# A change to a kernel

A Trainium2 kernel in raw Bass. Each change is traced through the code before it is run; then its result is given, and at the end why.

## The inputs

From the reference program:

~~~python
kernel_name = 'mk_macaron_d1_jaxref_r8_0d8d45'
~~~

The reference program's inputs, by name, type and shape:

~~~text
L0_attn_x: float32 [2, 1024, 128]
L0_attn_Wq: float32 [128, 128]
L0_attn_Wk: float32 [128, 128]
L0_attn_Wv: float32 [128, 128]
L0_ffn_Wqkv: float32 [6, 128, 3072]
L0_ffn_q_scale: float32 [6, 64]
L0_ffn_k_scale: float32 [6, 64]
L0_ffn_Wo: float32 [6, 1024, 128]
L0_ffn_ln_g: float32 [6, 128]
L0_ffn_ln_b: float32 [6, 128]
L0_ffn_W1: float32 [6, 128, 682]
L0_ffn_b1: float32 [6, 682]
L0_ffn_W2: float32 [6, 341, 128]
L0_ffn_b2: float32 [6, 128]
~~~

## The kernel

This version passes the check below. Parts that the changes do not touch are left out, as marked.

~~~python
import math
from contextlib import ExitStack
import numpy as np
import concourse.bass as bass
from concourse import mybir
F32 = mybir.dt.float32
BF16 = mybir.dt.bfloat16
I32 = mybir.dt.int32
ALU = mybir.AluOpType
ACT = mybir.ActivationFunctionType
AX = mybir.AxisListType
P = 128
SEQS, SEQ = 2, 1024
TPS = SEQ // P
TILES = SEQS * TPS
LAYERS = 6
HEADS, DH, WIN = 16, 64, 32
INNER = HEADS * DH
GH = 4
GROUPS = HEADS // GH
PAIRS = HEADS // 2
GW = GH * DH
SPAN = WIN + P
UNROLL = 2 * GROUPS
ITERS = TILES // 2
SLOTS = TILES * GROUPS
HID = 341
HCH = [(0, 128), (128, 128), (256, HID - 256)]
CT = 4
CHUNKS = TILES // CT
LAG_T, LAG_S, LAG_EXP, LAG_PT, LAG_AV, LAG_WO = 3, 4, 5, 6, 7, 8
LAG_TAIL = 5
NEG = -1.0e30
MAGIC = 0x5F3759DF
NEWTON = 3
RN_STEPS = 3 + 3 * NEWTON
NORM = 1.0 / math.sqrt(128.0)
def build(nc, x, wq, wk, wv, wqkv, qk_rows, qk_swap_rows, wo, ln_g, ln_b, w1, b1, w2, b2,
          rope_cos, rope_sin, ident, masks, out):
    with ExitStack() as ctx:
        def sb(name, shape, dt=F32):
            return ctx.enter_context(nc.sbuf_tensor(name, shape, dt))
        def ps(name):
            return ctx.enter_context(nc.psum_tensor(name, [P, 512], F32))
        def sem(name):
            return ctx.enter_context(nc.semaphore(name))
        X = sb("X", [P, TILES, P])
        XO = sb("XO", [P, TILES, P])
        XSA = sb("XSA", [P, TILES + 1, P])
        XSF = sb("XSF", [P, TILES + 1, P])
        IDF = sb("IDF", [P, P])
        IDB = sb("IDB", [P, P], BF16)
        MRAW = sb("MRAW", [P, 2, SPAN])
        MASK = sb("MASK", [P, ITERS, 2, SPAN], BF16)
        MASKO = sb("MASKO", [P, 2, SPAN], BF16)
        ROPEC = sb("ROPEC", [P, TPS, P])
        ROPES = sb("ROPES", [P, TPS, P])
        TABC = sb("TABC", [P, TPS, P])
        TABS = sb("TABS", [P, TPS, P])
        QKSC = sb("QKSC", [P, LAYERS, P])
        QKSW = sb("QKSW", [P, LAYERS, P])
        LNG = sb("LNG", [P, LAYERS])
        LNB = sb("LNB", [P, LAYERS])
        B1 = sb("B1", [P, 3, LAYERS, 2])
        B2 = sb("B2", [P, LAYERS, P])
        WQKV = sb("WQKV", [P, GROUPS, 3 * GW])
        WO = sb("WO", [P, PAIRS, P])
        W1 = sb("W1", [P, 2 * HID])
        W2 = sb("W2", [P, 3, P])
        WA = sb("WA", [P, 3, P])
        WAT = sb("WAT", [P, 3, P])
        KEEP = sb("KEEP", [P, ITERS])
        CARRY = sb("CARRY", [P, ITERS, DH])
        LVEC = sb("LVEC", [P, 2])
        BVEC = sb("BVEC", [P, 3, 2])
        B2L = sb("B2L", [P, P])
        XST = sb("XST", [P, 2, P])
        XT = sb("XT", [P, 2, P])
        SQ = sb("SQ", [P, 2, 2 * GW])
        SS = sb("SS", [P, 2, 2 * GH])
        SSC = sb("SSC", [P, 2, 2 * GH])
        HALF = sb("HALF", [P, 2, 2 * GH], I32)
        SEED = sb("SEED", [P, 2, 2 * GH])
        NT = sb("NT", [P, 2 * GH])
        RN = sb("RN", [P, UNROLL, 2 * GH])
        QKC = sb("QKC", [P, 2, 2 * GW])
        QKS = sb("QKS", [P, 2, 2 * GW])
        QKR = sb("QKR", [P, 4, 2 * GW])
        QT = sb("QT", [P, 2, 2, P])
        KT = sb("KT", [P, PAIRS, WIN + 2 * P])
        V = sb("V", [P, 2, INNER])
        VP = sb("VP", [WIN, 2, INNER])
        MX = sb("MX", [P, 2, GH])
        BIAS = sb("BIAS", [P, 2, GH])
        SUM = sb("SUM", [P, 2, GH])
        RSUM = sb("RSUM", [P, 2, GH])
        PR = sb("PR", [P, 4, GH, SPAN])
        PT = sb("PT", [P, 2, GH, P])
        PTP = sb("PTP", [WIN, 2, GH, WIN])
        OT = sb("OT", [P, 2, 2, P])
        ST = sb("ST", [P, TILES, 6])
        MV = sb("MV", [P, TILES, 2])
        LV = sb("LV", [P, TILES])
        LH = sb("LH", [P, TILES], I32)
        LT = sb("LT", [P, TILES])
        RSTD = sb("RSTD", [P, TILES])
        XN = sb("XN", [P, 2, CT, P])
        XNT = sb("XNT", [P, 2, CT * P])
        GL = sb("GL", [P, 3, CT * P])
        HT = sb("HT", [P, 2, 3, CT * P])
        YB = sb("YB", [P, 2, CT, P])
        GXT = TABC
        GQT = XNT[:, :, :].rearrange("p a b -> p (a b)")
        GKT = YB[:, :, :, :].rearrange("p a b c -> p (a b c)")
        GV = XN[:, :, :, :].rearrange("p a b c -> p (a b) c")
        GX = TABS
        GP = V
        GPT = HT[:, :, :, :].rearrange("p a b c -> p (a b c)")[:, 0:2 * SEQ].rearrange("p (a b) -> p a b", a=2)
        GMX = sb("GMX", [P, 2])
        GSUM = sb("GSUM", [P, 2])
        GRS = sb("GRS", [P, 2])
        QKP, VPS, TPS_, SA, SB_, PTPS, AVP, WOP = [ps(n) for n in ("b_qk", "b_v", "b_t", "b_sa", "b_sb", "b_pt", "b_av", "b_wo")]
        SP2 = [SA, SB_]
        XNP, YP = QKP, WOP
        GATE, LIN = [VPS, TPS_, SA], [SB_, PTPS, AVP]
# ... lines 126 to 129 left out
        wqkv_in = sem("wqkv_in")
        ffw_in = sem("ffw_in")
        lvec_ready = sem("lvec_ready")
        tab_ready = sem("tab_ready")
        qk_done = sem("qk_done"); qkv_done = sem("qkv_done"); rotT_done = sem("rotT_done"); scores_done = sem("scores_done")
        probsT_done = sem("probsT_done"); av_done = sem("av_done"); wo_done = sem("wo_done")
        squared = sem("squared"); v_ready = sem("v_ready"); qkT_ready = sem("qkT_ready")
        exp_done = sem("exp_done"); outT_ready = sem("outT_ready")
        rotprod_done = sem("rotprod_done"); summed = sem("summed"); rn_step = sem("rn_step"); max_done = sem("max_done"); bias_ready = sem("bias_ready")
        recip_done = sem("recip_done"); probs_ready = sem("probs_ready"); prevT_ready = sem("prevT_ready")
        probsT_ready = sem("probsT_ready"); vtail_ready = sem("vtail_ready")
        rot_added = sem("rot_added"); rot_ready = sem("rot_ready")
        xs_staged = sem("xs_staged"); xT_done = sem("xT_done"); xT_ready = sem("xT_ready")
        x_tile = sem("x_tile")
        shift_f = [sem(f"shift_f{i}") for i in range(2)]
        x_chunk = sem("x_chunk"); xn_ready = sem("xn_ready"); xnT_done = sem("xnT_done"); xnT_ready = sem("xnT_ready")
        y_done = sem("y_done"); yb_ready = sem("yb_ready")
        shift_a = [sem(f"shift_a{i}") for i in range(2)]
# ... lines 148 to 157 left out
        N_CONST = 13
        def tile_of(p, j):
            return p * 2 + j // GROUPS
        def slot_loop(e, L, half, slots):
            slots(L, half, e.snap(L * ITERS), 0, True, False)
            with e.Fori(1, ITERS) as p:
                slots(L, half, e.snap(L * ITERS + p), p, False, False)
            slots(L, half, e.snap(L * ITERS + ITERS), ITERS, False, True)
        def active(j, lag, first, last):
            return not (first and j < lag) and not (last and j >= lag)
        @block.sync
        def _(sp):
            sp.dma_start(XO[:, :, :], x.rearrange("b (t p) d -> p (b t) d", p=P)).then_inc(const_in, 16)
            sp.dma_start(IDF[:, :], ident).then_inc(const_in, 16)
            sp.dma_start(MRAW[:, :, :], masks).then_inc(const_in, 16)
            sp.dma_start(ROPEC[:, :, :], rope_cos).then_inc(const_in, 16)
# ... lines 174 to 180 left out
            for k, (lo, n) in enumerate(HCH):
                sp.dma_start(B1[0:n, k, :, :], b1[lo:lo + n]).then_inc(const_in, 16)
            def load_attention_weights(layer):
                src = wqkv[bass.ds(layer, 1), :, :].rearrange("a e n -> (a e) n")
                for part in range(3):
                    sp.dma_start(WQKV[:, :, part * GW:(part + 1) * GW],
                                 src[:, part * INNER:(part + 1) * INNER].rearrange("e (g c) -> e g c", g=GROUPS)).then_inc(wqkv_in, 16)
                sp.dma_start(WO[:, :, :], wo[bass.ds(layer, 1), :, :].rearrange("a (q p) n -> p (a q) n", p=P)).then_inc(wqkv_in, 16)
            def plain_wait():
                sp.wait_ge(const_in, 16 * (N_CONST + 3))
# ... lines 191 to 193 left out
            def shift_chunk(c, seen):
                sp.wait_ge(x_chunk, seen)
                plain_wait()
                t = c * CT
                sp.dma_start(XSA[1:P, t:t + CT, DH:P], X[0:P - 1, t:t + CT, DH:P]).then_inc(shift_a[c % 2], 16)
                n = CT - 1 if (t + CT) % TPS == 0 else CT
                sp.dma_start(XSA[0:1, t + 1:t + 1 + n, DH:P], X[P - 1:P, t:t + n, DH:P]).then_inc(shift_a[c % 2], 16)
            for half in range(2):
                for c in range(CHUNKS):
                    n = half * (LAYERS + 1) * CHUNKS + c
                    shift_chunk(c, n + 1)
                with sp.Fori(0, LAYERS) as l:
                    L = half * LAYERS + l
                    sp.wait_ge(x_chunk, sp.snap((half * (LAYERS + 1) + 1 + l) * CHUNKS))
                    plain_wait()
                    sp.dma_start(W1[:, :], w1[bass.ds(l, 1), :, :].rearrange("a e n -> (a e) n")).then_inc(ffw_in, 16)
                    w2l = w2[bass.ds(l, 1), :, :].rearrange("a h n -> (a h) n")
                    sp.dma_start(W2[:, 0:2, :], w2l[0:2 * P, :].rearrange("(k p) n -> p k n", p=P)).then_inc(ffw_in, 16)
                    sp.dma_start(W2[0:HID - 2 * P, 2, :], w2l[2 * P:HID, :]).then_inc(ffw_in, 16)
                    with sp.Fori(0, ITERS) as p:
                        for jt in range(2):
                            t = p * 2 + jt
                            sp.wait_ge(x_tile, sp.snap(L * TILES + p * 2 + jt + 2))
                            plain_wait()
                            sp.dma_start(XSF[1:P, bass.ds(t, 1), DH:P], X[0:P - 1, bass.ds(t, 1), DH:P]).then_inc(shift_f[jt], 16)
                            last_row = X[P - 1:P, bass.ds(t, 1), DH:P] if jt == 0 else CARRY[P - 1:P, bass.ds(p, 1), :]
                            sp.dma_start(XSF[0:1, bass.ds(t + 1, 1), DH:P], last_row).then_inc(shift_f[jt], 16)
                    sp.wait_ge(wo_done, sp.snap(L * SLOTS + SLOTS + 1))
                    plain_wait()
# ... lines 223 to 228 left out
            for c in range(2):
                sp.wait_ge(shift_a[c], 16 * CHUNKS * 2 * (LAYERS + 1))
            sp.wait_ge(wqkv_in, 64 * (2 * LAYERS + 1))
            sp.wait_ge(out_done, 16)
        @block.gpsimd
        def _(pool):
            pool.memset(B1[:, :, :, :], 0.0).then_inc(b1_cleared, 1)
            pool.memset(KEEP[:, :], 1.0).then_inc(const_ready, 1)
            pool.memset(XSA[:, :, :], 0.0).then_inc(const_ready, 1)
            pool.memset(XSF[:, :, :], 0.0).then_inc(const_ready, 1)
            pool.memset(KT[:, :, :], 0.0).then_inc(const_ready, 1)
            pool.memset(VP[:, :, :], 0.0).then_inc(const_ready, 1)
            pool.wait_ge(const_ready, 1)
            pool.memset(KEEP[:, TPS // 2 - 1:ITERS:TPS // 2], 0.0).then_inc(const_ready, 1)
            pool.wait_ge(const_in, 16 * (N_CONST + 3))
            pool.wait_ge(const_ready, 6)
            def slots(L, half, U, p, first, last):
                S, T = pool.snap(U * UNROLL), pool.snap(U * 2)
                for j in range(UNROLL):
                    if not last:
                        pool.wait_ge(rotprod_done, S + j + 1)
                        if not (first and j < 4):
                            pool.wait_ge(rotT_done, S + (j - 3))
                        pool.tensor_tensor(QKR[:, j % 4, :], QKC[:, j % 2, :], QKS[:, j % 2, :], ALU.add).then_inc(rot_added, 1)
                    if active(j, LAG_EXP, first, last):
                        s = j - LAG_EXP
                        pool.wait_ge(recip_done, S + (s + 1))
                        pr = PR[:, s % 4, :, :]
                        pool.tensor_tensor(pr, pr, RSUM[:, s % 2, :].unsqueeze(2).to_broadcast([P, GH, SPAN]), ALU.mult).then_inc(probs_ready, 1)
                    if active(j, 1, first, last):
                        s = j - 1
                        pool.wait_ge(rn_step, pool.snap(S * RN_STEPS + (s + 1) * RN_STEPS))
                        pool.wait_ge(rot_added, S + (s + 1))
                        kk = QKR[:, s % 4, GW:].rearrange("p (h d) -> p h d", h=GH)
                        pool.tensor_tensor(kk, kk, RN[:, s % UNROLL, GH:].unsqueeze(2).to_broadcast([P, GH, DH]), ALU.mult).then_inc(rot_ready, 1)
            for half in range(2):
                with pool.Fori(0, LAYERS) as l:
                    L = half * LAYERS + l
                    if half == 1:
                        pool.wait_ge(outer_done, 2)
                    for tab, rope, sc in ((TABC, ROPEC, QKSC), (TABS, ROPES, QKSW)):
                        pool.tensor_tensor(tab[:, :, :], rope[:, :, :], sc[:, bass.ds(l, 1), :].to_broadcast([P, TPS, P]), ALU.mult).then_inc(tab_ready, 1)
                    slot_loop(pool, L, half, slots)
        @block.tensor
        def _(pe):
# ... lines 274 to 277 left out
            def to_features(L, c):
                pe.wait_ge(xn_ready, pe.snap(L * CHUNKS + (c + 1)))
                if c:
                    pe.wait_ge(xnT_ready, pe.snap(L * CHUNKS + c))
                for i in range(CT):
                    t = nc.tensor.transpose(XNP[:, i * P:(i + 1) * P], XN[:, c % 2, i, :], IDF[:, :])
                t.then_inc(xnT_done, 1)
            def first_tile(count):
                pe.wait_ge(xs_staged, count)
                nc.tensor.transpose(VPS[:, 256:384], XST[:, 0, :], IDF[:, :]).then_inc(xT_done, 1)
            def slots(L, half, U, p, first, last):
                S, T = pe.snap(U * UNROLL), pe.snap(U * 2)
                S2 = pe.snap(S * 2)
                XB = pe.snap(T + L + half)
                for j in range(UNROLL):
                    b = j % 2
                    g, par = j % GROUPS, j // GROUPS
                    if not last:
                        if g == 0:
                            pe.wait_ge(xT_ready, XB + par + 1)
                        if not (first and j < 1):
                            pe.wait_ge(rotprod_done, S + j)
                        mm(QKP[:, :], XT[:, par, :], WQKV[:, g, 0:2 * GW], start=True, stop=True).then_inc(qk_done, 1)
                        if not (first and j < 1):
                            pe.wait_ge(v_ready, S + j)
                        mm(VPS[:, 0:GW], XT[:, par, :], WQKV[:, g, 2 * GW:], start=True, stop=True).then_inc(qkv_done, 1)
                    if active(j, LAG_AV, first, last):
                        s = j - LAG_AV
                        q, sg, spar = s % 2, s % GROUPS, (s // GROUPS) % 2
                        pe.wait_ge(probsT_ready, S + (s + 1))
                        pe.wait_ge(prevT_ready, S + (s + 1))
                        for i in range(GH):
                            hh, pr = i % 2, i // 2
                            col = sg * GW + i * DH
                            mm(AVP[DH * hh:DH * hh + DH, pr * P:(pr + 1) * P], V[:, spar, col:col + DH], PT[:, q, hh * 2 + pr, :],
# ... lines 313 to 316 left out
                            last_av = mm(AVP[DH * hh:DH * hh + DH, pr * P:pr * P + WIN], VP[0:WIN, spar, col:col + DH], PTP[0:WIN, q, hh * 2 + pr, :],
                                         start=False, stop=True, skip_group_check=True)
                        last_av.then_inc(av_done, 1)
                    if active(j, LAG_PT, first, last):
                        s = j - LAG_PT
                        pe.wait_ge(probs_ready, S + (s + 1))
                        for i in range(GH):
                            last_pt = nc.tensor.transpose(PTPS[:, i * P:(i + 1) * P], PR[:, s % 4, i, WIN:SPAN], IDF[:, :])
                        last_pt.then_inc(probsT_done, 1)
                    if g == GROUPS - 1 and not last:
                        pe.wait_ge(xs_staged, XB + par + 2)
                        pe.wait_ge(v_ready, S + j + 1)
                        nc.tensor.transpose(VPS[:, 256:384], XST[:, 1 - par, :], IDF[:, :]).then_inc(xT_done, 1)
                    if active(j, LAG_T, first, last):
                        s = j - LAG_T
                        pe.wait_ge(rot_ready, S + (s + 1))
# ... lines 333 to 368 left out
            def ffn(L, half):
                C, C3 = pe.snap(L * CHUNKS), pe.snap(L * (3 * CHUNKS))
                pe.wait_ge(ffw_in, pe.snap(L * 48 + 48))
                def up(c):
                    pe.wait_ge(xnT_ready, C + (c + 1))
                    for k, (lo, n) in enumerate(HCH):
                        if c:
                            pe.wait_ge(hT_ready, C3 + (3 * (c - 1) + k + 1))
                        mm(GATE[k][0:n, :], W1[:, HID + lo:HID + lo + n], XNT[:, c % 2, :], start=True, stop=True)
                        mm(LIN[k][0:n, :], W1[:, lo:lo + n], XNT[:, c % 2, :], start=True, stop=True).then_inc(w1_done, 1)
                def down(c):
                    pe.wait_ge(hT_ready, C3 + (3 * c + 3))
                    if c:
                        pe.wait_ge(yb_ready, C + c)
                    for i in range(CT):
                        for k, (lo, n) in enumerate(HCH):
                            y = mm(YP[:, i * P:(i + 1) * P], HT[0:n, c % 2, k, i * P:(i + 1) * P], W2[0:n, k, :],
                                   start=(k == 0), stop=(k == 2))
                    y.then_inc(y_done, 1)
                for c in range(CHUNKS):
                    up(c)
                    if c + 1 < CHUNKS:
                        to_features(L, c + 1)
                    if c:
                        down(c - 1)
                pe.wait_ge(hT_ready, C3 + (3 * CHUNKS - 2))
                first_tile(pe.snap(L * (TILES + 1) + (TILES + 2 + half)))
                down(CHUNKS - 1)
            def global_attention():
# ... lines 398 to 401 left out
                with pe.Fori(0, SEQS) as q:
                    G = pe.snap(q * TPS)
# ... lines 404 to 415 left out
                    def scores(i):
                        for n in range(2):
                            t = mm([[SA, SB_], [QKP, VPS]][i % 2][n][:, :], GQT[:, i * P:(i + 1) * P], GKT[:, n * 512:(n + 1) * 512], start=True, stop=True)
                        t.then_inc(g_s, 1)
# ... lines 420 to 438 left out
            for half in range(2):
# ... lines 440 to 442 left out
                first_tile(half * (LAYERS * (TILES + 1) + 1) + 1)
                with pe.Fori(0, LAYERS) as l:
                    L = half * LAYERS + l
                    pe.wait_ge(wqkv_in, pe.snap(L * 64 + 64))
                    slot_loop(pe, L, half, slots)
                    ffn(L, half)
        @block.scalar
        def _(act):
            A = nc.scalar.activation
            act.wait_ge(const_ready, 6)
            def first_tile(count):
                act.wait_ge(xT_done, count)
                A(XT[:, 0, :], VPS[:, 256:384], ACT.Copy).then_inc(xT_ready, 1)
            def slots(L, half, U, p, first, last):
                S, T = act.snap(U * UNROLL), act.snap(U * 2)
                S2 = act.snap(S * 2)
                XB = act.snap(T + L + half)
                for j in range(UNROLL):
                    b = j % 2
                    g, par = j % GROUPS, j // GROUPS
                    if not last:
                        act.wait_ge(qk_done, S + j + 1)
                        if not (first and j < 2):
                            act.wait_ge(summed, S + (j - 1))
                        A(SQ[:, b, :], QKP[:, :], ACT.Square).then_inc(squared, 1)
                        act.wait_ge(qkv_done, S + j + 1)
                        if not (first and j < UNROLL):
                            act.wait_ge(av_done, S + (j - UNROLL + 1))
                            act.wait_ge(vtail_ready, S + (j - UNROLL + 1))
                        A(V[:, par, g * GW:(g + 1) * GW], VPS[:, 0:GW], ACT.Copy).then_inc(v_ready, 1)
                    if active(j, LAG_EXP, first, last):
                        s = j - LAG_EXP
                        act.wait_ge(bias_ready, S + (s + 1))
                        if not (first and s < 2):
                            act.wait_ge(probsT_done, S + (s - 1))
                        if not (first and s < 4):
                            act.wait_ge(prevT_ready, S + (s - 3))
                        for hh in range(2):
                            for pr in range(2):
                                i = 2 * hh + pr
                                e = A(PR[:, s % 4, i, :], SP2[hh][:, pr * SPAN:(pr + 1) * SPAN], ACT.Exp, bias=BIAS[:, s % 2, i:i + 1],
                                      scale=RN[:, s % UNROLL, 2 * pr + hh:2 * pr + hh + 1], accum_out=SUM[:, s % 2, i:i + 1])
                            e.then_inc(exp_done, 1)
                    if active(j, LAG_AV, first, last):
                        s = j - LAG_AV
                        act.wait_ge(av_done, S + (s + 1))
                        if not (first and s < 2):
                            act.wait_ge(wo_done, S + s)
                        A(OT[:, s % 2, :, :], AVP[:, 0:2 * P].rearrange("p (a b) -> p a b", a=2), ACT.Copy).then_inc(outT_ready, 1)
                    if active(j, LAG_PT, first, last):
                        s = j - LAG_PT
                        act.wait_ge(probsT_done, S + (s + 1))
                        if not (first and s < 2):
                            act.wait_ge(av_done, S + (s - 1))
                        A(PT[:, s % 2, :, :], PTPS[:, :].rearrange("p (a b) -> p a b", a=GH), ACT.Copy).then_inc(probsT_ready, 1)
                    if g == GROUPS - 1 and not last:
                        act.wait_ge(xT_done, XB + par + 2)
                        A(XT[:, 1 - par, :], VPS[:, 256:384], ACT.Copy).then_inc(xT_ready, 1)
                    if active(j, LAG_T, first, last):
                        s = j - LAG_T
                        sg, spar = s % GROUPS, (s // GROUPS) % 2
                        act.wait_ge(rotT_done, S + (s + 1))
                        if not (first and s < 2):
                            act.wait_ge(scores_done, S2 + (2 * s - 2))
                        A(QT[:, s % 2, :, :], TPS_[:, 0:2 * P].rearrange("p (a b) -> p a b", a=2), ACT.Copy)
                        kps = TPS_[:, 2 * P:4 * P].rearrange("p (a b) -> p a b", a=2)
                        if spar:
                            A(KT[:, sg * 2:sg * 2 + 2, 0:WIN], kps[:, :, P - WIN:P], ACT.Copy, scale=KEEP[:, bass.ds(p + (s // UNROLL), 1)])
                        A(KT[:, sg * 2:sg * 2 + 2, WIN + spar * P:WIN + (spar + 1) * P], kps, ACT.Copy).then_inc(qkT_ready, 1)
            def ffn(L, half):
                C, C3 = act.snap(L * CHUNKS), act.snap(L * (3 * CHUNKS))
                act.wait_ge(lvec_ready, act.snap(L * 3 + 3))
                for c in range(CHUNKS):
                    act.wait_ge(xnT_done, C + (c + 1))
                    if c >= 2:
                        act.wait_ge(w1_done, C3 + 3 * (c - 1))
                    A(XNT[:, c % 2, :], XNP[:, :], ACT.Identity, scale=LVEC[:, 0:1], bias=LVEC[:, 1:2]).then_inc(xnT_ready, 1)
                    for k, (lo, n) in enumerate(HCH):
                        act.wait_ge(w1_done, C3 + (3 * c + k + 1))
                        if c:
                            act.wait_ge(hT_ready, C3 + (3 * (c - 1) + k + 1))
                        A(GL[0:n, k, :], GATE[k][0:n, :], ACT.Gelu, bias=BVEC[0:n, k, 1:2]).then_inc(gelu_ready, 1)
                first_tile(act.snap(L * (TILES + 1) + (TILES + 2 + half)))
            def global_attention():
                act.wait_ge(waT_done, 1)
                A(WAT[:, :, :], SA[:, 0:3 * P].rearrange("p (a b) -> p a b", a=3), ACT.Copy).then_inc(waT_ready, 1)
                with act.Fori(0, SEQS) as q:
                    G = act.snap(q * TPS)
# ... lines 531 to 551 left out
            for half in range(2):
# ... lines 553 to 555 left out
                with act.Fori(0, LAYERS) as l:
                    L = half * LAYERS + l
# ... lines 558 to 560 left out
        def _(dve):
# ... lines 562 to 573 left out
            def link(ins):
                ins.then_inc(ln_link, 1)
                links[1] += 1
            def linked():
                dve.wait_ge(ln_link, links[0] + links[1])
# ... lines 579 to 613 left out
            def statistics(src, lo=0, hi=TILES):
                for _ in statistics_steps(src, lo, hi):
                    pass
            STAT_LINKS = 5 + 3 * NEWTON
            EARLY = TILES - CT
            def normalize(dst, src, t):
                return dve.tensor_scalar(dst, src, MV[:, t, 0:1], RSTD[:, t:t + 1], ALU.subtract, ALU.mult)
            def enter_stack():
                statistics(XO)
                for c in range(CHUNKS):
                    for t in range(c * CT, (c + 1) * CT):
                        dve.tensor_scalar(XSA[:, t, 0:DH], XO[:, t, 0:DH], MV[:, t, 0:1], RSTD[:, t:t + 1], ALU.subtract, ALU.mult)
                        w = normalize(X[:, t, :], XO[:, t, :], t)
                    w.then_inc(x_chunk, 1)
            def norm_chunk(C, c):
                if c >= 2:
                    dve.wait_ge(xnT_done, C + (c - 1))
                for t in range(c * CT, (c + 1) * CT):
                    n = normalize(XN[:, c % 2, t - c * CT, :], XSF[:, t, :], t)
                n.then_inc(xn_ready, 1)
            def ffn_start(L, l, half):
# ... lines 635 to 644 left out
                C = dve.snap(L * CHUNKS)
# ... lines 646 to 648 left out
            def slots(L, half, U, p, first, last, early=None):
                S, T = dve.snap(U * UNROLL), dve.snap(U * 2)
# ... lines 651 to 653 left out
                def rn_steps(s):
                    b, rn = s % 2, RN[:, s % UNROLL, :]
                    k = s * RN_STEPS
                    def after(n):
                        dve.wait_ge(rn_step, R + (k + n))
# ... lines 659 to 668 left out
                    for it in range(NEWTON):
                        yield
                        after(3 + 3 * it)
                        dve.scalar_tensor_tensor(NT[:, :], rn, -0.5, rn, ALU.mult, ALU.mult).then_inc(rn_step, 1)
                        yield
                        after(4 + 3 * it)
                        dve.tensor_tensor(NT[:, :], NT[:, :], SSC[:, b, :], ALU.mult).then_inc(rn_step, 1)
                        yield
                        after(5 + 3 * it)
                        dve.scalar_tensor_tensor(rn, NT[:, :], 1.5, rn, ALU.add, ALU.mult).then_inc(rn_step, 1)
                def slot(j, step):
                    b = j % 2
                    g, par = j % GROUPS, j // GROUPS
                    step()
                    if not last:
# ... lines 684 to 689 left out
                        HF = DH // 2
                        def tab(t, lo, n):
                            v = t[:, bass.ds(tq + par, 1), :].rearrange("p o (a d) -> p (o a) d", a=2)[:, :, lo:lo + n]
                            return v.unsqueeze(2).to_broadcast([P, 2, GH, n])
# ... lines 694 to 696 left out
                        step()
                        dve.tensor_tensor(qs[:, :, :, HF:DH], raw[:, :, :, 0:HF], tab(TABS, HF, HF), ALU.mult).then_inc(rotprod_done, 1)
                        step()
                    if active(j, LAG_EXP, first, last):
                        s = j - LAG_EXP
                        dve.wait_ge(exp_done, S2 + (2 * s + 2))
                        if not (first and s < 2):
# ... lines 704 to 711 left out
                    if active(j, LAG_S, first, last):
# ... lines 713 to 717 left out
                        dve.wait_ge(max_done, S2 + (2 * s + 2))
                        dve.scalar_tensor_tensor(BIAS[:, s % 2, :].rearrange("p (a b) -> p a b", a=2), MX[:, s % 2, :].rearrange("p (a b) -> p a b", a=2), -1.0,
                                                 RN[:, s % UNROLL, 0:GH].rearrange("p (b a) -> p a b", a=2), ALU.mult, ALU.mult).then_inc(bias_ready, 1)
                    step()
                    if not last:
                        dve.tensor_reduce(SS[:, b, :], SQ[:, b, :].rearrange("p (h d) -> p h d", d=DH), AX.X, ALU.add).then_inc(summed, 1)
                    step()
                    if active(j, LAG_TAIL, first, last):
                        s = j - LAG_TAIL
                        sg, spar = s % GROUPS, (s // GROUPS) % 2
                        dve.wait_ge(v_ready, S + (s + 1))
                        if not first:
                            dve.wait_ge(av_done, S + (s - GROUPS + 2))
                        dve.tensor_copy(VP[0:WIN, 1 - spar, sg * GW:(sg + 1) * GW], V[P - WIN:P, spar, sg * GW:(sg + 1) * GW]).then_inc(vtail_ready, 1)
                    step()
                    if active(j, LAG_WO, first, last) and (j - LAG_WO) % GROUPS == GROUPS - 1:
# ... lines 734 to 738 left out
                        odd = (s // GROUPS) % 2
                        dve.tensor_tensor(XSF[:, bass.ds(tt, 1), 0:DH], o[:, :, 0:DH], xt[:, :, 0:DH], ALU.add).then_inc(half_f, 1)
                        if odd:
                            cp = p + (s // UNROLL)
                            rows = slice(P - WIN, P)
                            dve.tensor_tensor(CARRY[rows, bass.ds(cp, 1), :], o[rows, :, DH:P], X[rows, bass.ds(tt, 1), DH:P], ALU.add).then_inc(carried, 1)
                            dve.wait_ge(carried, dve.snap(U * 2 + ((s // UNROLL) * 2 + 1)))
                            dve.tensor_scalar(CARRY[rows, bass.ds(cp, 1), :], CARRY[rows, bass.ds(cp, 1), :], KEEP[rows, bass.ds(cp, 1)], None, ALU.mult).then_inc(carried, 1)
                        step()
                        dve.wait_ge(half_f, T + (s // GROUPS + 1))
                        dve.tensor_tensor(xt, o, xt, ALU.add).then_inc(x_tile, 1)
                    if g == 1 and not last:
                        if first and par == 0:
                            for c in range(2):
                                dve.wait_ge(shift_a[c], dve.snap((L + half + 1) * (16 * CHUNKS)))
                        if not (first and par == 0):
                            dve.wait_ge(xT_done, dve.snap(T + L + half) + par)
                        dve.tensor_scalar(XST[:, 1 - par:2 - par, :], XSA[:, bass.ds(p * 2 + par + 1, 1), :], 1.0, None, ALU.mult).then_inc(xs_staged, 1)
                    if not (last and j):
                        for _ in range(RN_STEPS):
                            step()
# ... lines 760 to 762 left out
            def ffn(L, l, half):
                C, C3 = dve.snap(L * CHUNKS), dve.snap(L * (3 * CHUNKS))
                def update(c):
                    dve.wait_ge(y_done, C + (c + 1))
                    dve.tensor_tensor(YB[:, c % 2, :, :], YP[:, :].rearrange("p (a b) -> p a b", a=CT), B2L[:, :].unsqueeze(1).to_broadcast([P, CT, P]), ALU.add).then_inc(yb_ready, 1)
                    dve.wait_ge(yb_ready, C + (c + 1))
                    tt = slice(c * CT, (c + 1) * CT)
                    dve.tensor_tensor(XSA[:, tt, 0:DH], YB[:, c % 2, :, 0:DH], X[:, tt, 0:DH], ALU.add).then_inc(half_a, 1)
                    dve.wait_ge(half_a, C + (c + 1))
                    dve.tensor_tensor(X[:, tt, :], YB[:, c % 2, :, :], X[:, tt, :], ALU.add).then_inc(x_chunk, 1)
                for c in range(CHUNKS):
                    if c >= 2:
                        dve.wait_ge(y_done, C + (c - 1))
                    for k, (lo, n) in enumerate(HCH):
                        dve.wait_ge(gelu_ready, C3 + (3 * c + k + 1))
                        dve.scalar_tensor_tensor(HT[0:n, c % 2, k, :], LIN[k][0:n, :], BVEC[0:n, k, 0:1], GL[0:n, k, :], ALU.add, ALU.mult).then_inc(hT_ready, 1)
                    if c == 0:
                        norm_chunk(C, 2)
                        for i in range(2):
                            dve.wait_ge(shift_f[i], dve.snap(L * (32 * ITERS) + 32 * ITERS))
                        statistics(XSF, EARLY, TILES)
                        norm_chunk(C, 3)
                    if c == CHUNKS - 1:
                        dve.wait_ge(shift_a[0], dve.snap((half * (LAYERS + 1) + 1 + l) * (16 * CHUNKS) + 32))
                        stage_first()
                    if c:
                        update(c - 1)
                update(CHUNKS - 1)
            def stage_first():
                dve.tensor_scalar(XST[:, 0, :], XSA[:, 0, :], 1.0, None, ALU.mult).then_inc(xs_staged, 1)
            def leave_stack(n):
                dve.wait_ge(x_chunk, n)
                dve.scalar_tensor_tensor(XO[:, :, :], X[:, :, :], 0.5, XO[:, :, :], ALU.mult, ALU.add).then_inc(outer_done, 1)
            def global_attention():
                with dve.Fori(0, SEQS) as q:
                    G = dve.snap(q * TPS)
# ... lines 799 to 804 left out
                    for n, bank in enumerate((TPS_, PTPS)):
                        dve.tensor_copy(GKT[:, n * 512:(n + 1) * 512], bank[:, :]).then_inc(g_projc, 1)
                    dve.tensor_copy(GV[:, 4:8, :], WOP[:, :].rearrange("p (a b) -> p a b", a=4)).then_inc(g_projc, 1)
                    def finish(i):
                        dve.wait_ge(g_av, G + (i + 1))
                        dve.wait_ge(g_rs, G + (i + 1))
                        xt = XO[:, bass.ds(q * TPS + i, 1), :]
                        dve.scalar_tensor_tensor(xt, AVP[:, 0:P].rearrange("p (a b) -> p a b", a=1), GRS[:, i % 2:i % 2 + 1], xt, ALU.mult, ALU.add).then_inc(g_out, 1)
                    for i in range(TPS):
                        dve.wait_ge(g_s, G + (i + 1))
# ... lines 815 to 822 left out
                        dve.wait_ge(g_link, dve.snap((G + i) * 4 + 2))
                        dve.tensor_scalar(GMX[:, i % 2:i % 2 + 1], GMX[:, i % 2:i % 2 + 1], -1.0, None, ALU.mult).then_inc(g_max, 1)
                        dve.wait_ge(g_exp, G + (i + 1))
                        dve.tensor_tensor(GSUM[:, i % 2:i % 2 + 1], BIAS[:, i % 2, 0:1], BIAS[:, i % 2, 1:2], ALU.add).then_inc(g_link, 1)
                        dve.wait_ge(g_link, dve.snap((G + i) * 4 + 3))
                        dve.reciprocal(GRS[:, i % 2:i % 2 + 1], GSUM[:, i % 2:i % 2 + 1]).then_inc(g_link, 1)
                        dve.wait_ge(g_link, dve.snap((G + i) * 4 + 4))
                        dve.tensor_scalar(GRS[:, i % 2:i % 2 + 1], GRS[:, i % 2:i % 2 + 1], NORM, None, ALU.mult).then_inc(g_rs, 1)
                        dve.wait_ge(g_pt, G + (i + 1))
                        if i >= 2:
# ... lines 833 to 836 left out
            for half in range(2):
                if half == 1:
# ... lines 839 to 841 left out
                    global_attention()
                    dve.wait_ge(g_out, TILES)
                    dve.tensor_copy(LT[:, 0:1], ROPEC[:, 0, 0:1]).then_inc(outer_done, 1)
                    for c in range(2):
                        dve.wait_ge(shift_a[c], (LAYERS + 1) * 16 * CHUNKS)
                    enter_stack()
                for c in range(2):
                    dve.wait_ge(shift_a[c], (half * (LAYERS + 1) + 1) * 16 * CHUNKS)
                stage_first()
                with dve.Fori(0, LAYERS) as l:
                    L = half * LAYERS + l
                    dve.wait_ge(tab_ready, dve.snap(L * 2 + 2))
                    early = ffn_start(L, l, half)
# ... lines 855 to 861 left out
    half = np.arange(0, DH, 2, dtype=f)
# ... lines 863 to 873 left out
def mask_constants():
    i, key = np.arange(P)[:, None], np.arange(SPAN)[None, :] - WIN
    seen = (i >= key) & (i - key <= WIN)
    both = np.stack([seen & (key >= 0), seen], 1)
    return np.where(both, 0.0, NEG).astype(np.float32)
def kernel(**inputs):
# ... lines 880 to 895 left out
    args = [nc.dram_tensor(k, v.shape, F32, kind="ExternalInput").ap() for k, v in arrays.items()]
    out = nc.dram_tensor("y", (SEQS, SEQ, P), F32, kind="ExternalOutput").ap()
# ... lines 898 to 901 left out
~~~

## The check

Each version is built for the chip and then run in the instruction-level simulator with its race detector on. The run must end, and the outputs must be finite and agree with the reference within bounds. A version can fail by a data race, a semaphore race, a deadlock, NaN or inf, wrong values, a read of memory that it has not written, or a refusal by the build. The simulator fills memory that was never written with NaN and refuses most reads of bytes that still belong to an earlier tile.

## Change 1, to the kernel above

~~~diff
--- before.py
+++ after.py
@@ -5,6 +5,7 @@
 from concourse import mybir
 F32 = mybir.dt.float32
 BF16 = mybir.dt.bfloat16
+F32R = mybir.dt.float32r
 I32 = mybir.dt.int32
 ALU = mybir.AluOpType
 ACT = mybir.ActivationFunctionType
@@ -63,7 +64,8 @@
         LNB = sb("LNB", [P, LAYERS])
         B1 = sb("B1", [P, 3, LAYERS, 2])
         B2 = sb("B2", [P, LAYERS, P])
-        WQKV = sb("WQKV", [P, GROUPS, 3 * GW])
+        WQH = sb("WQH", [P, GROUPS, 3 * GW], F32R)
+        WQL = sb("WQL", [P, GROUPS, 3 * GW], F32R)
         WO = sb("WO", [P, PAIRS, P])
         W1 = sb("W1", [P, 2 * HID])
         W2 = sb("W2", [P, 3, P])
@@ -75,7 +77,8 @@
         BVEC = sb("BVEC", [P, 3, 2])
         B2L = sb("B2L", [P, P])
         XST = sb("XST", [P, 2, P])
-        XT = sb("XT", [P, 2, P])
+        XTH = sb("XTH", [P, 2, P], F32R)
+        XTL = sb("XTL", [P, 2, P], F32R)
         SQ = sb("SQ", [P, 2, 2 * GW])
         SS = sb("SS", [P, 2, 2 * GH])
         SSC = sb("SSC", [P, 2, 2 * GH])
@@ -85,6 +88,7 @@
         RN = sb("RN", [P, UNROLL, 2 * GH])
         QKC = sb("QKC", [P, 2, 2 * GW])
         QKS = sb("QKS", [P, 2, 2 * GW])
+        WRAW = [SQ, QKC, QKS]
         QKR = sb("QKR", [P, 4, 2 * GW])
         QT = sb("QT", [P, 2, 2, P])
         KT = sb("KT", [P, PAIRS, WIN + 2 * P])
@@ -130,6 +134,7 @@
         wqkv_in = sem("wqkv_in")
         ffw_in = sem("ffw_in")
         lvec_ready = sem("lvec_ready")
+        wq_high = sem("wq_high"); wq_split = sem("wq_split")
         tab_ready = sem("tab_ready")
         qk_done = sem("qk_done"); qkv_done = sem("qkv_done"); rotT_done = sem("rotT_done"); scores_done = sem("scores_done")
         probsT_done = sem("probsT_done"); av_done = sem("av_done"); wo_done = sem("wo_done")
@@ -139,7 +144,7 @@
         recip_done = sem("recip_done"); probs_ready = sem("probs_ready"); prevT_ready = sem("prevT_ready")
         probsT_ready = sem("probsT_ready"); vtail_ready = sem("vtail_ready")
         rot_added = sem("rot_added"); rot_ready = sem("rot_ready")
-        xs_staged = sem("xs_staged"); xT_done = sem("xT_done"); xT_ready = sem("xT_ready")
+        xs_staged = sem("xs_staged"); xT_done = sem("xT_done"); xT_high = sem("xT_high"); xT_low = sem("xT_low")
         x_tile = sem("x_tile")
         shift_f = [sem(f"shift_f{i}") for i in range(2)]
         x_chunk = sem("x_chunk"); xn_ready = sem("xn_ready"); xnT_done = sem("xnT_done"); xnT_ready = sem("xnT_ready")
@@ -183,8 +188,7 @@
             def load_attention_weights(layer):
                 src = wqkv[bass.ds(layer, 1), :, :].rearrange("a e n -> (a e) n")
                 for part in range(3):
-                    sp.dma_start(WQKV[:, :, part * GW:(part + 1) * GW],
-                                 src[:, part * INNER:(part + 1) * INNER].rearrange("e (g c) -> e g c", g=GROUPS)).then_inc(wqkv_in, 16)
+                    sp.dma_start(WRAW[part][:, :, :].rearrange("p a b -> p (a b)"), src[:, part * INNER:(part + 1) * INNER]).then_inc(wqkv_in, 16)
                 sp.dma_start(WO[:, :, :], wo[bass.ds(layer, 1), :, :].rearrange("a (q p) n -> p (a q) n", p=P)).then_inc(wqkv_in, 16)
             def plain_wait():
                 sp.wait_ge(const_in, 16 * (N_CONST + 3))
@@ -242,6 +246,14 @@
             pool.memset(KEEP[:, TPS // 2 - 1:ITERS:TPS // 2], 0.0).then_inc(const_ready, 1)
             pool.wait_ge(const_in, 16 * (N_CONST + 3))
             pool.wait_ge(const_ready, 6)
+            def split_weights(layers):
+                pool.wait_ge(wqkv_in, pool.snap(layers * 64 + 64))
+                for part, raw in enumerate(WRAW):
+                    raw = raw[:, :, :].rearrange("p a b -> p (a b)").rearrange("p (g c) -> p g c", g=GROUPS)
+                    hi, lo = [w[:, :, part * GW:(part + 1) * GW] for w in (WQH, WQL)]
+                    pool.tensor_tensor(hi, raw, KEEP[:, 0:1].unsqueeze(2).to_broadcast([P, GROUPS, GW]), ALU.mult).then_inc(wq_high, 1)
+                    pool.wait_ge(wq_high, pool.snap(layers * 3 + (part + 1)))
+                    pool.tensor_tensor(lo, raw, hi, ALU.subtract).then_inc(wq_split, 1)
             def slots(L, half, U, p, first, last):
                 S, T = pool.snap(U * UNROLL), pool.snap(U * 2)
                 for j in range(UNROLL):
@@ -266,6 +278,7 @@
                     L = half * LAYERS + l
                     if half == 1:
                         pool.wait_ge(outer_done, 2)
+                    split_weights(L)
                     for tab, rope, sc in ((TABC, ROPEC, QKSC), (TABS, ROPES, QKSW)):
                         pool.tensor_tensor(tab[:, :, :], rope[:, :, :], sc[:, bass.ds(l, 1), :].to_broadcast([P, TPS, P]), ALU.mult).then_inc(tab_ready, 1)
                     slot_loop(pool, L, half, slots)
@@ -282,6 +295,10 @@
                 for i in range(CT):
                     t = nc.tensor.transpose(XNP[:, i * P:(i + 1) * P], XN[:, c % 2, i, :], IDF[:, :])
                 t.then_inc(xnT_done, 1)
+            def by_parts(bank, g, par, lo, hi):
+                mm(bank, XTH[:, par, :], WQH[:, g, lo:hi], start=True, stop=False)
+                mm(bank, XTH[:, par, :], WQL[:, g, lo:hi], start=False, stop=False)
+                return mm(bank, XTL[:, par, :], WQH[:, g, lo:hi], start=False, stop=True)
             def first_tile(count):
                 pe.wait_ge(xs_staged, count)
                 nc.tensor.transpose(VPS[:, 256:384], XST[:, 0, :], IDF[:, :]).then_inc(xT_done, 1)
@@ -294,18 +311,20 @@
                     g, par = j % GROUPS, j // GROUPS
                     if not last:
                         if g == 0:
-                            pe.wait_ge(xT_ready, XB + par + 1)
+                            pe.wait_ge(xT_low, XB + par + 1)
                         if not (first and j < 1):
                             pe.wait_ge(rotprod_done, S + j)
-                        mm(QKP[:, :], XT[:, par, :], WQKV[:, g, 0:2 * GW], start=True, stop=True).then_inc(qk_done, 1)
+                        by_parts(QKP[:, :], g, par, 0, 2 * GW).then_inc(qk_done, 1)
                         if not (first and j < 1):
                             pe.wait_ge(v_ready, S + j)
-                        mm(VPS[:, 0:GW], XT[:, par, :], WQKV[:, g, 2 * GW:], start=True, stop=True).then_inc(qkv_done, 1)
+                        by_parts(VPS[:, 0:GW], g, par, 2 * GW, 3 * GW).then_inc(qkv_done, 1)
                     if active(j, LAG_AV, first, last):
                         s = j - LAG_AV
                         q, sg, spar = s % 2, s % GROUPS, (s // GROUPS) % 2
                         pe.wait_ge(probsT_ready, S + (s + 1))
                         pe.wait_ge(prevT_ready, S + (s + 1))
+                        if g == GROUPS - 1 and not last:
+                            pe.wait_ge(xT_low, XB + par + 2)
                         for i in range(GH):
                             hh, pr = i % 2, i // 2
                             col = sg * GW + i * DH
@@ -317,16 +336,15 @@
                             last_av = mm(AVP[DH * hh:DH * hh + DH, pr * P:pr * P + WIN], VP[0:WIN, spar, col:col + DH], PTP[0:WIN, q, hh * 2 + pr, :],
                                          start=False, stop=True, skip_group_check=True)
                         last_av.then_inc(av_done, 1)
+                    if g == GROUPS - 2 and not last:
+                        pe.wait_ge(xs_staged, XB + par + 2)
+                        nc.tensor.transpose(AVP[:, 256:384], XST[:, 1 - par, :], IDF[:, :]).then_inc(xT_done, 1)
                     if active(j, LAG_PT, first, last):
                         s = j - LAG_PT
                         pe.wait_ge(probs_ready, S + (s + 1))
                         for i in range(GH):
                             last_pt = nc.tensor.transpose(PTPS[:, i * P:(i + 1) * P], PR[:, s % 4, i, WIN:SPAN], IDF[:, :])
                         last_pt.then_inc(probsT_done, 1)
-                    if g == GROUPS - 1 and not last:
-                        pe.wait_ge(xs_staged, XB + par + 2)
-                        pe.wait_ge(v_ready, S + j + 1)
-                        nc.tensor.transpose(VPS[:, 256:384], XST[:, 1 - par, :], IDF[:, :]).then_inc(xT_done, 1)
                     if active(j, LAG_T, first, last):
                         s = j - LAG_T
                         pe.wait_ge(rot_ready, S + (s + 1))
@@ -443,7 +461,7 @@
                 first_tile(half * (LAYERS * (TILES + 1) + 1) + 1)
                 with pe.Fori(0, LAYERS) as l:
                     L = half * LAYERS + l
-                    pe.wait_ge(wqkv_in, pe.snap(L * 64 + 64))
+                    pe.wait_ge(wq_split, pe.snap(L * 3 + 3))
                     slot_loop(pe, L, half, slots)
                     ffn(L, half)
         @block.scalar
@@ -452,7 +470,7 @@
             act.wait_ge(const_ready, 6)
             def first_tile(count):
                 act.wait_ge(xT_done, count)
-                A(XT[:, 0, :], VPS[:, 256:384], ACT.Copy).then_inc(xT_ready, 1)
+                A(XTH[:, 0, :], VPS[:, 256:384], ACT.Copy).then_inc(xT_high, 1)
             def slots(L, half, U, p, first, last):
                 S, T = act.snap(U * UNROLL), act.snap(U * 2)
                 S2 = act.snap(S * 2)
@@ -483,21 +501,22 @@
                                 e = A(PR[:, s % 4, i, :], SP2[hh][:, pr * SPAN:(pr + 1) * SPAN], ACT.Exp, bias=BIAS[:, s % 2, i:i + 1],
                                       scale=RN[:, s % UNROLL, 2 * pr + hh:2 * pr + hh + 1], accum_out=SUM[:, s % 2, i:i + 1])
                             e.then_inc(exp_done, 1)
+                    if g == GROUPS - 2 and not last:
+                        act.wait_ge(xT_done, XB + par + 2)
                     if active(j, LAG_AV, first, last):
                         s = j - LAG_AV
                         act.wait_ge(av_done, S + (s + 1))
                         if not (first and s < 2):
                             act.wait_ge(wo_done, S + s)
                         A(OT[:, s % 2, :, :], AVP[:, 0:2 * P].rearrange("p (a b) -> p a b", a=2), ACT.Copy).then_inc(outT_ready, 1)
+                    if g == GROUPS - 2 and not last:
+                        A(XTH[:, 1 - par, :], AVP[:, 256:384], ACT.Copy).then_inc(xT_high, 1)
                     if active(j, LAG_PT, first, last):
                         s = j - LAG_PT
                         act.wait_ge(probsT_done, S + (s + 1))
                         if not (first and s < 2):
                             act.wait_ge(av_done, S + (s - 1))
                         A(PT[:, s % 2, :, :], PTPS[:, :].rearrange("p (a b) -> p a b", a=GH), ACT.Copy).then_inc(probsT_ready, 1)
-                    if g == GROUPS - 1 and not last:
-                        act.wait_ge(xT_done, XB + par + 2)
-                        A(XT[:, 1 - par, :], VPS[:, 256:384], ACT.Copy).then_inc(xT_ready, 1)
                     if active(j, LAG_T, first, last):
                         s = j - LAG_T
                         sg, spar = s % GROUPS, (s // GROUPS) % 2
@@ -697,6 +716,13 @@
                         step()
                         dve.tensor_tensor(qs[:, :, :, HF:DH], raw[:, :, :, 0:HF], tab(TABS, HF, HF), ALU.mult).then_inc(rotprod_done, 1)
                         step()
+                    if g == 1 and not last:
+                        if first and par == 0:
+                            for c in range(2):
+                                dve.wait_ge(shift_a[c], dve.snap((L + half + 1) * (16 * CHUNKS)))
+                        if not (first and par == 0):
+                            dve.wait_ge(xT_done, dve.snap(T + L + half) + par)
+                        dve.tensor_scalar(XST[:, 1 - par:2 - par, :], XSA[:, bass.ds(p * 2 + par + 1, 1), :], 1.0, None, ALU.mult).then_inc(xs_staged, 1)
                     if active(j, LAG_EXP, first, last):
                         s = j - LAG_EXP
                         dve.wait_ge(exp_done, S2 + (2 * s + 2))
@@ -718,6 +744,9 @@
                         dve.wait_ge(max_done, S2 + (2 * s + 2))
                         dve.scalar_tensor_tensor(BIAS[:, s % 2, :].rearrange("p (a b) -> p a b", a=2), MX[:, s % 2, :].rearrange("p (a b) -> p a b", a=2), -1.0,
                                                  RN[:, s % UNROLL, 0:GH].rearrange("p (b a) -> p a b", a=2), ALU.mult, ALU.mult).then_inc(bias_ready, 1)
+                    if g == GROUPS - 2 and not last:
+                        dve.wait_ge(xT_high, dve.snap(T + L + half) + (par + 2))
+                        dve.tensor_tensor(XTL[:, 1 - par, :], AVP[:, 256:384], XTH[:, 1 - par, :], ALU.subtract).then_inc(xT_low, 1)
                     step()
                     if not last:
                         dve.tensor_reduce(SS[:, b, :], SQ[:, b, :].rearrange("p (h d) -> p h d", d=DH), AX.X, ALU.add).then_inc(summed, 1)
@@ -747,13 +776,6 @@
                         step()
                         dve.wait_ge(half_f, T + (s // GROUPS + 1))
                         dve.tensor_tensor(xt, o, xt, ALU.add).then_inc(x_tile, 1)
-                    if g == 1 and not last:
-                        if first and par == 0:
-                            for c in range(2):
-                                dve.wait_ge(shift_a[c], dve.snap((L + half + 1) * (16 * CHUNKS)))
-                        if not (first and par == 0):
-                            dve.wait_ge(xT_done, dve.snap(T + L + half) + par)
-                        dve.tensor_scalar(XST[:, 1 - par:2 - par, :], XSA[:, bass.ds(p * 2 + par + 1, 1), :], 1.0, None, ALU.mult).then_inc(xs_staged, 1)
                     if not (last and j):
                         for _ in range(RN_STEPS):
                             step()
@@ -787,9 +809,13 @@
                         stage_first()
                     if c:
                         update(c - 1)
+                first_low(dve.snap(L * (TILES + 1) + (TILES + 2 + half)))
                 update(CHUNKS - 1)
             def stage_first():
                 dve.tensor_scalar(XST[:, 0, :], XSA[:, 0, :], 1.0, None, ALU.mult).then_inc(xs_staged, 1)
+            def first_low(count):
+                dve.wait_ge(xT_high, count)
+                dve.tensor_tensor(XTL[:, 0, :], VPS[:, 256:384], XTH[:, 0, :], ALU.subtract).then_inc(xT_low, 1)
             def leave_stack(n):
                 dve.wait_ge(x_chunk, n)
                 dve.scalar_tensor_tensor(XO[:, :, :], X[:, :, :], 0.5, XO[:, :, :], ALU.mult, ALU.add).then_inc(outer_done, 1)
@@ -848,6 +874,7 @@
                 for c in range(2):
                     dve.wait_ge(shift_a[c], (half * (LAYERS + 1) + 1) * 16 * CHUNKS)
                 stage_first()
+                first_low(half * (LAYERS * (TILES + 1) + 1) + 1)
                 with dve.Fori(0, LAYERS) as l:
                     L = half * LAYERS + l
                     dve.wait_ge(tab_ready, dve.snap(L * 2 + 2))
~~~

### Trace

1. Diff in order.
- Names F32R. `WQKV` becomes `WQH`/`WQL`, `XT` becomes `XTH`/`XTL`, all F32R. `WRAW` aliases `SQ, QKC, QKS`.
- New semaphores `wq_high`, `wq_split`, `xT_high`, `xT_low`; `xT_ready` goes.
- SP loads the weights into `WRAW`; Pool gets `split_weights`.
- PE gets `by_parts` (three matmuls into QKP or VPS) and an `xT_low` wait before AV. The tile transpose moves from VPS at g=3 to `AVP[:, 256:384]` at g=2. The layer wait becomes `wq_split`.
- ACT writes `XTH`, at g=2 from AVP.
- DVE stages `XST` earlier in the slot, subtracts into `XTL` at g=2, and calls `first_low` in ffn and at the start of each half.

2. Space. The printed SBUF tensors of the old kernel add up to about 193,500 bytes per partition. Growth is 12,288 for the weights and 1,024 for XTL, about 206,800 in all. The Trainium skill's SBUF page leaves about 208 KiB, 212,992 bytes. Lines 126 to 129 are unseen, but about 6 KB remain.

3. Shapes and types. `SQ`, `QKC` and `QKS` each hold 2*512 = 1024 floats, which equals INNER; `(g c)` is 4 by 256. Both matmul operands are F32R, with N = 512 and 256, at most one bank. Pool touches only SBUF. The XTL subtract has one PSUM input and one SBUF input, so it does not hit the limit of one PSUM tensor input on VectorE. The body of `mm` is left out.

4. Is `KEEP[:, 0:1]` one? The memset writes 1.0, then `KEEP[:, TPS // 2 - 1:ITERS:TPS // 2]` clears columns 3 and 7. Column 0 stays 1.0, and Pool has waited for `const_ready` 6. So hi is the F32R rounding of raw and lo is the remainder. Pool reads hi after `pool.wait_ge(wq_high, ...)`, so the warning about consecutive Pool instructions is met.

5. Can the DMA into SQ/QKC/QKS race with slot work? SP waits `wo_done` at L*SLOTS+SLOTS+1 before the part with the next load (lines 223 to 228 left out). The last output projection depends on AV, probabilities, exp, bias, norms and rotations, hence on the last reads of SQ (`summed`) and QKC/QKS (`rot_added`). It also follows every PE read of WQH/WQL. In the next layer ACT writes SQ after `qk_done`, and PE issues that matmul after `wq_split >= 3L+3`, which follows all raw reads. DVE's writes to QKC/QKS come from QKP, so they too follow that matmul. WO is covered because Pool waited for the full 64.

6. Does the half switch deadlock? Pool waits `outer_done` 2, then splits, then makes the tables; DVE waits `tab_ready` only after `outer_done`, `stage_first` and `first_low`. `first_low` needs ACT and PE `first_tile`, neither of which needs Pool's split. No cycle appears in the printed lines; parts of `global_attention` are left out.

7. Counts. Half 0: one first tile, then per layer 16 plus 1. After six layers 1+6*17 = 103; half 1 starts with 6*17+1+1 = 104. In layer 0, p=0: j=0 waits `xT_low` 1, j=2 produces 2, j=4 waits 2, j=6 produces 3. At p=1, XB=2 and j=0 waits 3. At p=7, XB=14, j=6 produces 17, and ffn's `first_tile` uses 0+16+2 = 18. They agree.

8. XST reuse. At j=1 of p=1 DVE waits `xT_done` 2, the transpose that read `XST[:, 1]`. At j=5 of p=0 it waits 1, the first tile's read of `XST[:, 0]`. Tile 16 at p=7 is inside XSA's 17 tiles, zeroed where nothing is loaded.

9. Does the transpose into AVP collide with ACT's OT read? At j=2 PE has already passed AV's wait on `probsT_ready` for the same s. ACT makes that PT copy in slot j-1 after the previous OT copy, so AVP is free. ACT then waits `xT_done` before the OT copy at j=2: both PE writes have ended. In the first pass no AV is active at j=2 or 6; the earlier AVP readers included DVE ffn work and the j=2 subtract, both before the `xs_staged` increment PE awaits.

10. Can DVE's XTL read collide with ACT or the next AV? DVE waits `xT_high`, which follows both ACT reads of AVP at that slot. At j=3 PE runs `pe.wait_ge(xT_low, XB + par + 2)` before AV, and ACT's next OT copy awaits that `av_done`. In the first pass the AV at j=3 is skipped and the j=7 AV waits for 3. The ffn's LIN[2] writes come later on PE, after the p=7 wait. Bank × quadrant sharing is therefore ordered.

11. Accumulation bits. The fp32 transpose may clear AVP's bits, but AV's group has ended and OT reads data, not bits. The next AV starts its own groups; the flags in lines 313 to 316 are left out. `by_parts` runs start, middle, stop back to back in one bank, and the transpose no longer shares VPS during slots.

12. Is there a cycle at j=2? DVE waits `scores_done` for s=j-4 and then `xT_high`. PE's scores need exp of s=j-5, which ACT runs in slot j before its `xT_done` wait. The PE transpose needs `xs_staged` from DVE slot j-1, and AV s=j-7 needs PT from ACT slot j-1. ACT's `wo_done` S+s, with one extra count from setup, needs the projection of slot j-9, issued in PE slot j-1. PE at j=3 then waits for DVE's j=2 subtract. All edges point back. `prevT_ready` sits in left-out lines and is not moved.

13. XTH/XTL rewrite. At j=2 ACT writes `[1 - par]`, last read by PE matmuls issued before the transpose. The PSUM and TensorE pages give matmuls completing in program order, so `xT_done` covers them. At p=7 the unused tile 16 goes to index 0; ffn's `first_tile` overwrites it only after `stage_first`, which follows the earlier subtract on DVE.

14. VPS in ffn. PE's `first_tile` waits `hT_ready` for k=0 of the last chunk, so GATE[0] has been read. ACT reads VPS, then DVE after `xT_high`. `down` writes WOP, and the next layer's `by_parts` waits `xT_low`. DVE's preceding `update(c - 1)` needs `down(2)`, issued before `first_tile`; `update(3)` needs `down(3)`, which does not wait for `first_low`. No cycle.

15. Precision: hi*hi + lo*hi + hi*lo omits only lo*lo, so the error stays small. Weighing: no fault was found. The riskiest access is DVE's `XTL` read of AVP, closed by `pe.wait_ge(xT_low, XB + par + 2)` before AV and by `xT_high`. What remains is F32R acceptance by the build and the unseen lines. The forecast is a pass.

Verdict before the run: it passes the check (chance of passing: 82 in 100).

### Result

The version passed the check.

## Why change 1 passed

A near version failed with a data race:

~~~text
PsumBankConflict: PSUM bank conflict (core 0): Activation READ(b_av) and the earlier PE WRITE(b_av) both use PSUM bank 6, partitions 0-31, and nothing orders them: the earlier instruction is PE instruction #186 and engine Activation is only synchronized with PE instructions through #185.
Prior Instruction I-1337 :  PE Matmult wait:S[xs_staged]>=R[PE_tmp_1334] out=[dt.float32@b_av_set+256:[[512, 128], [1, 128]]] in=[dt.float32@IDF_set:[[128, 128], [1, 128]], dt.float32@XST_set+128:[[256, 128], [1, 128]]] start_tensor_calc=True stop_tensor_calc=True is_transpose=True tile_size=(128, 128) tile_position=(0, 0)  update:S[xT_done]++1
[cut]
~~~

From that version to this one:

~~~diff
--- before.py
+++ after.py
@@ -502,4 +502,6 @@
                                       scale=RN[:, s % UNROLL, 2 * pr + hh:2 * pr + hh + 1], accum_out=SUM[:, s % 2, i:i + 1])
                             e.then_inc(exp_done, 1)
+                    if g == GROUPS - 2 and not last:
+                        act.wait_ge(xT_done, XB + par + 2)
                     if active(j, LAG_AV, first, last):
                         s = j - LAG_AV
@@ -509,5 +511,4 @@
                         A(OT[:, s % 2, :, :], AVP[:, 0:2 * P].rearrange("p (a b) -> p a b", a=2), ACT.Copy).then_inc(outT_ready, 1)
                     if g == GROUPS - 2 and not last:
-                        act.wait_ge(xT_done, XB + par + 2)
                         A(XTH[:, 1 - par, :], AVP[:, 256:384], ACT.Copy).then_inc(xT_high, 1)
                     if active(j, LAG_PT, first, last):
~~~

The place where the near version broke is bank b_av at `g == GROUPS - 2`. PE issues AV with `av_done`, then `nc.tensor.transpose(AVP[:, 256:384], ...)` into the same bank. ACT's OT copy reads `AVP[:, 0:2 * P]`. The columns are disjoint, but `av_done` covers only AV and says nothing of the transpose behind it.

The passing version puts `act.wait_ge(xT_done, XB + par + 2)` ahead of the OT copy, so both PE writes have ended before ACT reads. The near version had that wait only after the OT copy, in front of the `XTH` copy. Its message fits: PE instruction #186, the transpose to `b_av_set+256` updating `xT_done`, is unordered against an Activation read synchronised through #185. The part of the message shown does not print the reader, but the code leaves only the OT copy: in the near version the `XTH` copy, and every later ACT read of the bank, comes after the `xT_done` wait.

The deciding rule is bank conflict by bank and partitions, not by address. It comes from the message, and the Trainium skill's PSUM page agrees for bank × quadrant, with collisions at disjoint columns measured on trn2.

The other side is closed by DVE waiting `xT_high` before its subtract and by `pe.wait_ge(xT_low, XB + par + 2)` before the next AV.

The trace in hindsight. The forecast was right. Step 9 decided it: it placed the `xT_done` wait before the OT copy at j=2, which is exactly what the near version lacks. Step 10 closed the DVE read. The recounts hold: 193,504 + 13,312 = 206,816 bytes, first-tile counts 1, 18 and 104, `xT_low` 3 at p=1. Steps 2, 3, 5, 6, 11 and 12 rested partly on left-out lines. The pass settles their doubts about F32R acceptance, space, the weight-load timing and a half-switch deadlock, in the checker only; a chip was not run. Step 15 named DVE's `XTL` read, closed by the `xT_low` and `xT_high` waits, as the riskiest access, whereas the near version broke on the ACT side.

To carry over. When a PE write is moved into a PSUM bank × quadrant that another engine reads, check that every read of that bank × quadrant, even at other columns, waits for the last PE write to it issued before the read, not only for the one that made its data.
